# A change to a kernel

A Trainium2 kernel in Tile for eight cores. Each change is traced through the code before it is run; then its result is given, and at the end why.

## The inputs

From the reference program:

~~~python
kernel_name = 'mk_recurrent_d1_jaxref_r8_1de646'
_drawn_inputs = setup_float32
def setup_float32(seed: int=0):
    np.random.seed(seed)
    _w = jnp.asarray
    def _L0_attn_setup():
        import jax, jax.numpy as jnp
        import numpy as np
        import math
        B, S, D, H = (4, 256, 128, 16)
        DK = D // H
        key = jax.random.key(0)
        ks = jax.random.split(key, 5)
        scale = 1.0 / math.sqrt(D)
        return {'x': jax.random.normal(ks[0], (B, S, D), dtype=jnp.float32), 'Wv': jax.random.normal(ks[1], (D, D), dtype=jnp.float32) * scale, 'bv': jax.random.normal(ks[2], (D,), dtype=jnp.float32) * scale, 'Wo': jax.random.normal(ks[3], (D, D), dtype=jnp.float32) * scale, 'bo': jax.random.normal(ks[4], (D,), dtype=jnp.float32) * scale}
    _L0_attn_in = _L0_attn_setup()
    def _L0_ffn_setup():
        import jax, jax.numpy as jnp
        import numpy as np
        E = 8
        TOP_K = 2
        LN_EPS = 1e-05
        def _layernorm(x, g, b):
            mu = jnp.mean(x, axis=-1, keepdims=True)
            var = jnp.var(x, axis=-1, keepdims=True)
            return (x - mu) * jax.lax.rsqrt(var + LN_EPS) * g + b
        key = jax.random.key(0)
        ks = jax.random.split(key, 4)
        B, T, H, HF = (4, 256, 128, 256)
        s_in = 1.0 / np.sqrt(H)
        s_hid = 1.0 / np.sqrt(HF)
        return {'x': jax.random.normal(ks[0], (B, T, H), dtype=jnp.float32), 'ln_g': jnp.ones((H,), dtype=jnp.float32), 'ln_b': jnp.zeros((H,), dtype=jnp.float32), 'rW': jax.random.normal(ks[1], (H, E), dtype=jnp.float32) * s_in, 'rb': jnp.zeros((E,), dtype=jnp.float32), 'W1': jax.random.normal(ks[2], (E, H, HF), dtype=jnp.float32) * s_in, 'b1': jnp.zeros((E, HF), dtype=jnp.float32), 'W2': jax.random.normal(ks[3], (E, HF, H), dtype=jnp.float32) * s_hid, 'b2': jnp.zeros((E, H), dtype=jnp.float32)}
    _L0_ffn_in = _L0_ffn_setup()
    _d = {'L0_attn_x': _L0_attn_in['x'], 'L0_attn_Wv': _L0_attn_in['Wv'], 'L0_attn_bv': _L0_attn_in['bv'], 'L0_attn_Wo': _L0_attn_in['Wo'], 'L0_attn_bo': _L0_attn_in['bo'], 'L0_ffn_ln_g': _L0_ffn_in['ln_g'], 'L0_ffn_ln_b': _L0_ffn_in['ln_b'], 'L0_ffn_rW': _L0_ffn_in['rW'], 'L0_ffn_rb': _L0_ffn_in['rb'], 'L0_ffn_W1': _L0_ffn_in['W1'], 'L0_ffn_b1': _L0_ffn_in['b1'], 'L0_ffn_W2': _L0_ffn_in['W2'], 'L0_ffn_b2': _L0_ffn_in['b2']}
    _x0 = _d['L0_attn_x']
    _d['L0_attn_x'] = jax.random.normal(jax.random.fold_in(jax.random.key(0), 1), (4, 1024, 128), dtype=_x0.dtype)
    del _x0
    return _d
def setup_float32(seed=0):
    import zlib
    import numpy as np
    out = dict(_drawn_inputs(seed))
    spreads = {'L0_ffn_ln_g': (1.0, 0.2),
     'L0_ffn_ln_b': (0.0, 0.1),
     'L0_ffn_rb': (0.0, 0.1),
     'L0_ffn_b1': (0.0, 0.292),
     'L0_ffn_b2': (0.0, 0.1)}
    factors = {}
    for name, (base, spread) in spreads.items():
        noise = np.random.default_rng([zlib.crc32(name.encode()), seed]).standard_normal(out[name].shape)
        drawn = base * np.exp(spread * noise) if base else spread * noise
        out[name] = jnp.asarray(drawn.astype(out[name].dtype))
    for name, factor in factors.items():
        out[name] = (out[name] * factor).astype(out[name].dtype)
    return out
def setup_inputs():
    return {k: jnp.asarray(v).astype(jnp.bfloat16) for k, v in setup_float32(0).items()}
~~~

## The kernel

This version passes the check below. Lines that stand in the diff are not repeated here, as marked.

~~~python
# ... lines 1 to 3 stand in the diff
from concourse.libnrt import (
    PhysicalAddress,
    get_dma_mask_from_physical,
    logical_to_physical_core_id,
)
from concourse.kernels.custom_comms.operand import DstId, remote_transfer
BF = mybir.dt.bfloat16
F32 = mybir.dt.float32
U32 = mybir.dt.uint32
AF = mybir.ActivationFunctionType
ALU = mybir.AluOpType
AX = mybir.AxisListType
ENG = mybir.EngineType
NODE = 128
# ... lines 18 to 26 stand in the diff
    return {
        "L0_attn_x": (("core_a", "core_b"), None, None),
        "L0_attn_Wv": ("hbm", None),
        "L0_attn_bv": ("hbm",),
    }
def _phys(logical, parity):
    return logical_to_physical_core_id(logical, parity, trn_type="TRN2")
def _same_map():
    return all(_phys(c, 0) == _phys(c, 1) for c in range(NODE))
def _mask(ps, pd, n, taken=0):
    free = get_dma_mask_from_physical(ps, pd) & ~taken
    mine = [e for e in range(16) if free >> e & 1][:n]
    assert len(mine) == n
    return sum(1 << e for e in mine)
def _send(arm, rank, src, dst, sem, n, taken=0):
    lg = arm.logical % NODE
    pd = _phys(lg - lg % 8 + rank, arm.node_id_4 & 1)
    mask = _mask(arm.pa.phys, pd, n, taken)
    pa = PhysicalAddress.from_phys(pd)
    return (
        remote_transfer(
            dst_ids=[DstId(rid=pa.rid, pnc=pa.pnc)],
            dma_engine_mask=mask,
            remote_sem=sem,
            src=src,
            dst=dst,
        ),
        mask,
    )
def kernel(tc, ins, outs):
    nc = tc.nc
    out = outs[0]
    arms_n = NODE if _same_map() else 4 * NODE
    x = ins["L0_attn_x"]
    W1, W2 = ins["L0_ffn_W1"], ins["L0_ffn_W2"]
    Wo = ins["L0_attn_Wo"]
    with (
        tc.sbuf_pool(name="sb", bufs=1) as sb,
        tc.sbuf_pool(name="eb", bufs=16) as eb,
        tc.sbuf_pool(name="hb", bufs=6) as hbp,
        tc.psum_pool(name="ps", bufs=3) as ps,
        tc.psum_pool(name="pa", bufs=1) as pacc,
        tc.manual_schedule(engines={ENG.PE, ENG.Activation, ENG.DVE, ENG.Pool, ENG.SP}),
    ):
        V, G, A, P = nc.vector, nc.gpsimd, nc.scalar, nc.tensor
        def S(dtype=F32):
            return ps.tile([128, 1024 if dtype == F32 else 2048], dtype, tag="S", name="S")
        def bankA(shape, dtype=F32):
            return pacc.tile(shape, dtype, tag="A", name="bA")
# ... lines 76 to 116 stand in the diff
        for pr in range(4):
            T_t = sb.tile([128, 2 * 40 * 128], BF, name=f"T{pr}")
# ... lines 119 to 161 stand in the diff
                dst,
                lhsT=wvp[:, q, :, :].rearrange("p j k -> p (j k)"),
                rhs=xT[:, 512 * c : 512 * c + 512],
                start=True,
                stop=True,
# ... lines 167 to 187 stand in the diff
        zT = sb.tile([128, 512], F32, name="zT")
        zTb = sb.tile([128, 512], BF, name="zTb")
# ... lines 190 to 201 stand in the diff
            q, s = divmod(n, 10)
            tiles = [S(), S()]
            for j in range(4):
                o = 512 * (j % 2)
                for i, j0, w in ORDER[q][s]:
                    P.matmul(
                        tiles[j // 2][:, o : o + 128 * w],
                        lhsT=pT[q][32 * j : 32 * j + 8, 128 * i : 128 * i + 128],
                        rhs=pT[q][32 * j : 32 * j + 8, 128 * j0 : 128 * (j0 + w)],
                        start=True,
                        stop=True,
                        tile_position=(32 * j, 0),
                    )
                    o += 128 * w
            return tiles
        def exps(n, tiles):
            q, s = divmod(n, 10)
            w = 128 * sum(c[2] for c in ORDER[q][s])
            for pr in range(2):
                E = eb.tile([128, 2, 512], BF, tag="E", name="E")
                Es[n, pr] = E
                A.activation(
                    E[:, :, 0:w],
                    tiles[pr][:].rearrange("p (h n) -> p h n", h=2)[:, :, 0:w],
                    AF.Exp,
                    scale=SCALE,
                    bias=-SHIFT,
                )
        def flips(n):
            q, s = divmod(n, 10)
            i, j0, w = ORDER[q][s][0]
            if len(ORDER[q][s]) > 1:
                return
            skip = 1 if j0 == i else 0
            slot = SLOTS.index((j0 + skip, i // 4))
            for pr in range(2):
                V.transpose(
                    Ts[2 * q + pr][:, :, 4 * slot : 4 * (slot + w - skip), i % 4, :],
                    Es[n, pr][:, :, 128 * skip : 128 * w].rearrange("p h (n c) -> p h n c", c=32),
                )
        acc = {}
        def open_acc(q, which):
            t = (bankA if which == "A" else bankB)([128, 4, 8, 9])
            P.matmul(
                t[:].rearrange("p a b c -> p (a b c)"), lhsT=ident[:], rhs=zero[:],
                start=True, stop=False, skip_group_check=True,
            )
            acc[q, which] = t
        def av(n):
            q, s = divmod(n, 10)
            accA = acc[q, "A"]
            for hq in range(4):
                E, o = Es[n, hq // 2], 0
                for i, j0, w in ORDER[q][s]:
                    for j in range(j0, j0 + w):
                        P.matmul(
                            accA[:, hq, j, :],
                            lhsT=E[:, hq % 2, o : o + 128],
                            rhs=vaug[:, i, 4 * q + hq, :],
                            start=False,
                            stop=False,
                            skip_group_check=True,
                        )
                        o += 128
        def low(q, slot, heads=range(4)):
            j, gi = SLOTS[slot]
            nr = NROWS[slot]
            accB = acc[q, "B"][:].rearrange("p h (g a) k -> p h g a k", g=2)
            for hq in heads:
                for b in range(4):
                    P.matmul(
                        accB[0 : 32 * nr, hq, gi, :, :],
                        lhsT=Ts[2 * q + hq // 2][:, hq % 2, 4 * slot + b, 0:nr, :].rearrange("p i c -> p (i c)"),
                        rhs=vbd[:, 4 * (j - 1) + b, :, 4 * q + hq, :],
                        start=False,
                        stop=False,
                        skip_group_check=True,
                    )
        def spill(q):
            bsb = sb.tile([128, 4, 8, 9], BF, name=f"bsb{q}")
            V.tensor_copy(bsb[:], acc[q, "B"][:])
            acc[q, "S"] = bsb
        def merge(q):
            accA, bsb = acc[q, "A"], acc[q, "S"]
            for gi in range(2):
                for i in range(4):
                    for a in range(4):
                        P.matmul(
                            accA[:, :, 4 * gi + i, :],
                            lhsT=wsel[:, i, 96 - 32 * a : 224 - 32 * a],
                            rhs=bsb[:, :, 4 * gi + a, :],
                            start=False,
# ... lines 294 to 299 stand in the diff
            V.tensor_tensor(
                o_tok[:, 4 * q : 4 * q + 4, :, :],
                acc[q, "A"][:, :, :, 0:8],
                rec[:].to_broadcast([128, 4, 8, 8]),
                op=ALU.mult,
# ... lines 305 to 331 stand in the diff
            for a in range(4):
                for b in range(4):
                    nc.sync.dma_start(
                        out=vbd[32 * a : 32 * a + 32, :, a, :, :].rearrange(
                            "p (j b) h k -> p j b (h k)", b=4
# ... lines 337 to 349 stand in the diff
                P.transpose(pz[:, 128 * t : 128 * t + 128], zh[:, t, :], identf[:])
# ... lines 351 to 366 stand in the diff
        def route_prob():
            sm = sb.tile([128, 4, 1], F32, name="sm")
            V.tensor_reduce(sm[:], R["ex"][:], axis=AX.X, op=ALU.add)
            V.reciprocal(sm[:], sm[:])
            pr = R["pr"] = sb.tile([128, 4, 8], F32, name="pr")
            G.tensor_tensor(pr[:], R["ex"][:], b48(sm[:]), op=ALU.mult)
        tri = sb.tile([128, 8, 8], F32, name="tri")
        def route_tri():
            G.memset(tri[:], 1.0)
            G.affine_select(
                out=tri[:], in_=tri[:], pattern=[[1, 8], [-1, 8]], compare_op=ALU.is_gt, fill=0.0,
                base=0, channel_multiplier=0,
            )
        def route_cmp():
            pr = R["pr"]
            gt = R["gt"] = sb.tile([128, 4, 8, 8], F32, name="gt")
            eq = sb.tile([128, 4, 8, 8], F32, name="eq")
            mine = pr[:].rearrange("p t (e o) -> p t e o", o=1).to_broadcast([128, 4, 8, 8])
            other = pr[:].rearrange("p t (o e) -> p t o e", o=1).to_broadcast([128, 4, 8, 8])
            V.tensor_tensor(gt[:], other, mine, op=ALU.is_gt)
            V.tensor_tensor(eq[:], other, mine, op=ALU.is_equal)
            G.tensor_tensor(
                eq[:], eq[:],
                tri[:].rearrange("p (o e) f -> p o e f", o=1).to_broadcast([128, 4, 8, 8]), op=ALU.mult,
            )
            G.tensor_tensor(gt[:], gt[:], eq[:], op=ALU.add)
        def route_top():
            rank = sb.tile([128, 4, 8], F32, name="rank")
            V.tensor_reduce(rank[:], R["gt"][:], axis=AX.X, op=ALU.add)
            msk = R["msk"] = sb.tile([128, 4, 8], F32, name="msk")
            V.scalar_tensor_tensor(msk[:], rank[:], 1.5, R["pr"][:], op0=ALU.is_lt, op1=ALU.mult)
            dn = sb.tile([128, 4, 1], F32, name="dn")
            V.tensor_reduce(dn[:], msk[:], axis=AX.X, op=ALU.add)
            V.tensor_scalar(dn[:], dn[:], 1e-8, None, op0=ALU.max)
            V.reciprocal(dn[:], dn[:])
            wtok = R["wtok"] = sb.tile([128, 4, 8], BF, name="wtok")
            G.tensor_tensor(wtok[:], msk[:], b48(dn[:]), op=ALU.mult)
        def route_spread():
# ... lines 405 to 426 stand in the diff
                    slot, hq = lows[q].pop(0)
                    low(q, slot, [hq])
            def add_lows(q, *slots):
                lows[q] += [(s, h) for s in slots for h in range(4)]
            def step(n, early=None, mid=None):
                t = scores(n)
                exps(n, t)
# ... lines 434 to 442 stand in the diff
                    pv[:, i, :, :], lhsT=xT[:, 128 * i : 128 * i + 128], rhs=wvT[:], start=True, stop=True
                )
            V.tensor_tensor(
                vaug[:, :, :, 0:8],
                pv[:],
# ... lines 448 to 534 stand in the diff
                ph = W1o[e] = S()
                for u in range(2):
                    P.matmul(
                        ph[:, 512 * u : 512 * u + 512],
                        lhsT=w1_sb[:, e, 128 * u : 128 * u + 128],
                        rhs=zTb[:],
                        start=True,
                        stop=True,
                    )
            hws = {}
            def act(e):
                for u in range(2):
                    k = 2 * e + u
                    hid = hbp.tile([128, 512], BF, tag="hid", name="hid")
                    hw = hbp.tile([128, 512], BF, tag="hw", name="hw")
                    A.activation(
                        hid[:], W1o[e][:, 512 * u : 512 * u + 512], AF.Gelu, bias=cols[:, 2 + k : 3 + k]
                    )
                    eng = G if k in (2, 5, 8, 11) else V
                    eng.tensor_tensor(hw[:], hid[:], wb[:, e, :], op=ALU.mult)
                    hws[e, u] = hw
            def down(e):
                for u in range(2):
                    for t in range(4):
                        P.matmul(
                            mixt["m"][:, t, :],
                            lhsT=hws[e, u][:, 128 * t : 128 * t + 128],
                            rhs=w2_sb[:, e, u, :],
                            start=False,
# ... lines 564 to 577 stand in the diff
                start=True, stop=False, skip_group_check=True,
            )
            for t in range(4):
                P.matmul(
                    mix[:, t, :], lhsT=wT[:, 128 * t : 128 * t + 128], rhs=b2_sb[:],
                    start=False, stop=False, skip_group_check=True,
                )
# ... lines 585 to 605 stand in the diff
                s05[:], sp[:], 0.5,
                bo05[:].rearrange("p (o d) -> p o d", o=1).to_broadcast([128, 4, 128]),
                op0=ALU.mult, op1=ALU.add,
            )
            for e in range(3, 8):
                if e + 1 < 8:
                    up(e + 1)
# ... lines 613 to 620 stand in the diff
                V.tensor_tensor(u[:, h, :], mix[:, h, :], xno[:, h, :], op=ALU.add)
                A.activation(th[:, h, :], u[:, h, :], AF.Tanh, scale=0.5)
            for h in hs:
                V.tensor_tensor(u[:, h, :], u[:, h, :], s05[:, h, :], op=ALU.mult)
            for h in hs:
                V.scalar_tensor_tensor(u[:, h, :], th[:, h, :], 1.0, u[:, h, :], op0=ALU.add, op1=ALU.mult)
                V.tensor_tensor(res[:, h, :], u[:, h, :], x_own[:, h, :], op=ALU.add)
            resf = res[:].rearrange("p t d -> p (t d)")
            for arm in tc.SwitchCoreId([ENG.Pool], n=arms_n):
                rank = arm.logical % 8
                a, _ = _send(arm, 0, resf, fin[:, rank, :], cc.sems[0].sem, 8)
                cc.remote_dma_fused([a])
                if rank == 0:
                    cc.wait_inc(cc.sems[0], 64, acquire=[fin_t[:]])
            nc.sync.dma_start(
                out=out[:, :, :].rearrange("b (h p t) d -> p (b h) (t d)", h=2, t=4), in_=fin
            )
~~~

## The check

Each version is built for the chip and then run in the instruction-level simulator with its race detector on. The run must end, and the outputs must be finite and agree with the reference within bounds. A version can fail by a data race, a semaphore race, a deadlock, NaN or inf, wrong values, a read of memory that it has not written, or a refusal by the build. The simulator fills memory that was never written with NaN and refuses most reads of bytes that still belong to an earlier tile. Tile gives a tile its slot at its first write; tiles of one tag take their slots in the order in which the code first writes them, while other ready work may be reordered; a deadlock over slots is found when the kernel is built.

## Change 1, to the kernel above

~~~diff
--- before.py
+++ after.py
@@ -1,3 +1,4 @@
+import contextlib
 import math
 import concourse.bass as bass
 from concourse import masks, mybir
@@ -18,9 +19,10 @@
 EPS = 1e-5
 SCALE = 1.0 / math.sqrt(8.0)
 SHIFT = 40.0
+SAFE = 110.0
 _LO = [[(0, 0, 4)], [(1, 1, 3)], [(2, 2, 2), (3, 2, 2)]]
 _HI = [[(0, 4, 4)], [(1, 4, 4)], [(2, 4, 4)], [(3, 4, 4)], [(4, 4, 4)], [(5, 5, 3)], [(6, 6, 2), (7, 6, 2)]]
-ORDER = [_LO + _HI, _HI + _LO]
+ORDER = [_LO + _HI, _LO + _HI]
 SLOTS = [(1, 0), (2, 0), (3, 0), (4, 0), (5, 0), (6, 0), (7, 0), (5, 1), (6, 1), (7, 1)]
 NROWS = [1, 2, 2, 4, 4, 4, 4, 1, 2, 2]
 def input_shard_spec():
@@ -76,41 +78,58 @@
         def bankB(shape, dtype=F32):
             return pacc.tile(shape, dtype, tag="B", name="bB")
         x_sb = sb.tile([128, 8, 128], BF, name="x_sb")
-        xv = x[0, :, :].rearrange("(p i) d -> p i d", i=8)
-        nc.sync.dma_start(out=x_sb[:, 0:4, :], in_=xv[:, 0:4, :])
-        A.dma_start(out=x_sb[:, 4:8, :], in_=xv[:, 4:8, :])
+        for g, eng in ((0, nc.sync), (1, A)):
+            eng.dma_start(
+                out=x_sb[:, 4 * g : 4 * g + 4, :],
+                in_=x[0, 512 * g : 512 * g + 512, :].rearrange("(p t) d -> p t d", t=4),
+            )
         wv_sb = sb.tile([64, 128], BF, name="wv_sb")
         nc.sync.dma_start(out=wv_sb[:], in_=ins["L0_attn_Wv"][:, :])
         epsb = sb.tile([128, 1], F32, name="epsb")
         rows = sb.tile([32, 128], BF, name="rows")
         V.memset(rows[:], 0.0)
         V.memset(epsb[:], EPS)
-        nhalf = sb.tile([128, 8, 1], F32, name="nhalf")
-        V.memset(nhalf[:], -0.5)
+        warm = sb.tile([128, 1], F32, name="warm")
         bv = ins["L0_attn_bv"]
         for q in range(2):
             A.dma_start(
                 out=rows[q : q + 1, :].rearrange("o (j c) -> o j c", j=4)[:, :, 0:8],
                 in_=bv[32 * q : 32 * q + 32].rearrange("(o j k) -> o j k", o=1, j=4),
             )
-        warm = sb.tile([128, 1], F32, name="warm")
-        A.activation(warm[:], epsb[:], AF.Exp)
+        A.activation(warm[:], epsb[:], AF.Sqrt)
         nc.sync.dma_start(out=rows[2:18, :], in_=ins["L0_ffn_b1"][:, :].rearrange("e (u f) -> (e u) f", u=2))
         nc.sync.dma_start(out=rows[18:19, :], in_=ins["L0_ffn_ln_g"][:].rearrange("(o d) -> o d", o=1))
         nc.sync.dma_start(out=rows[19:20, :], in_=ins["L0_ffn_ln_b"][:].rearrange("(o d) -> o d", o=1))
         bvb = sb.tile([128, 64], BF, name="bvb")
         nc.sync.dma_start(out=bvb[:], in_=bv[:].partition_broadcast(128))
+        wo_sb = sb.tile([128, 128], BF, name="wo_sb")
+        rw_sb = sb.tile([128, 8], BF, name="rw_sb")
+        rbb = sb.tile([128, 8], BF, name="rbb")
+        bob = sb.tile([128, 128], BF, name="bob")
+        b2_sb = sb.tile([8, 128], BF, name="b2_sb")
+        w1_sb = sb.tile([128, 8, 256], BF, name="w1_sb")
+        w2_sb = sb.tile([128, 8, 2, 128], BF, name="w2_sb")
+        nc.sync.dma_start(out=rw_sb[:], in_=ins["L0_ffn_rW"][:, :])
+        nc.sync.dma_start(out=rbb[:], in_=ins["L0_ffn_rb"][:].partition_broadcast(128))
+        nc.sync.dma_start(out=wo_sb[:], in_=Wo[:, :])
+        nc.sync.dma_start(out=bob[:], in_=ins["L0_attn_bo"][:].partition_broadcast(128))
+        nc.sync.dma_start(out=b2_sb[:], in_=ins["L0_ffn_b2"][:, :])
         ident = sb.tile([128, 128], BF, name="ident")
         masks.make_identity(nc, ident[:])
         wvp = sb.tile([128, 2, 4, 32], BF, name="wvp")
         V.memset(wvp[:], 0.0)
+        zero = sb.tile([128, 288], BF, name="zero")
+        V.memset(zero[:], 0.0)
+        nhalf = sb.tile([128, 8, 1], F32, name="nhalf")
+        V.memset(nhalf[:], -0.5)
+        wsel = sb.tile([128, 4, 224], BF, name="wsel")
+        V.memset(wsel[:], 0.0)
         vaug = sb.tile([128, 8, 8, 9], BF, name="vaug")
         V.memset(vaug[:], 1.0)
-        zero = sb.tile([128, 288], BF, name="zero")
-        V.memset(zero[:], 0.0)
-        wsel = sb.tile([128, 4, 224], BF, name="wsel")
-        V.memset(wsel[:], 0.0)
+        pid = G.partition_id()
+        own0 = (pid % 2) * 4
         vbd_t = sb.tile([128, 28 * 4 * 72], BF, name="vbd")
+        G.memset(vbd_t[:].bitcast(U32), 0)
         vbd = vbd_t[:].rearrange("p (n a h k) -> p n a h k", a=4, h=8, k=9)
         identf = sb.tile([128, 128], F32, name="identf")
         Ts = []
@@ -119,43 +138,46 @@
             Ts.append(T_t[:].rearrange("p (h s i c) -> p h s i c", h=2, i=4, c=32))
         st = sb.tile([128, 8, 6], F32, name="st")
         mv = sb.tile([128, 8, 2], F32, name="mv")
+        sd = sb.tile([128, 8, 1], F32, name="sd")
         mr = sb.tile([128, 8, 3], F32, name="mr")
-        nmr = sb.tile([128, 8, 1], F32, name="nmr")
         v2 = sb.tile([128, 8, 1], F32, name="v2")
         xn = sb.tile([128, 8, 128], BF, name="xn")
         xT = sb.tile([128, 1024], BF, name="xT")
         cols = sb.tile([128, 32], F32, name="cols")
         wvT = sb.tile([128, 64], BF, name="wvT")
-        def stats(lo, hi):
+        def bn(lo, hi):
             for i in range(lo, hi):
                 V.bn_stats(st[:, i, :], x_sb[:, i, :])
+        def aggr(lo, hi):
+            for i in range(lo, hi):
                 V.bn_aggr(mv[:, i, :], st[:, i, :])
-            V.tensor_scalar(v2[:, lo:hi, :], mv[:, lo:hi, 1:2], EPS, None, op0=ALU.add)
-            G.tensor_tensor(mr[:, lo:hi, 1:2], v2[:, lo:hi, :], nhalf[:, lo:hi, :], op=ALU.pow)
-        stats(0, 4)
-        V.scalar_tensor_tensor(
-            nmr[:, 0:4, :], mv[:, 0:4, 0:1], -1.0, mr[:, 0:4, 1:2], op0=ALU.mult, op1=ALU.mult
-        )
+            A.activation(sd[:, lo:hi, :], mv[:, lo:hi, 1:2], AF.Sqrt, bias=epsb[:])
+        def norm(eng, i):
+            eng.tensor_scalar(
+                xn[:, i, :], x_sb[:, i, :], mv[:, i, 0:1], mr[:, i, 1:2], op0=ALU.subtract, op1=ALU.mult
+            )
         pt = S(BF)
         pw = pt[:, 1024:2048]
         P.transpose(pw[:, 0:64], wv_sb[:], ident[0:64, 0:64])
         A.copy(wvp[:, :, :, 0:8], pw[:, 0:64].rearrange("p (q j k) -> p q j k", q=2, j=4))
+        bn(0, 4)
+        aggr(0, 4)
+        bn(4, 6)
+        V.reciprocal(mr[:, 0:4, 1:2], sd[:, 0:4, :])
         A.copy(wvT[:], pw[:, 0:64])
         P.transpose(pw[:, 64:96], rows[:], ident[0:32, 0:32])
         A.copy(cols[:], pw[:, 64:96])
-        for i in range(4):
-            A.activation(xn[:, i, :], x_sb[:, i, :], AF.Identity, scale=mr[:, i, 1:2], bias=nmr[:, i, :])
+        for i, eng in enumerate((V, V, V, G)):
+            norm(eng, i)
         for i in range(4):
             P.transpose(pt[:, 128 * i : 128 * i + 128], xn[:, i, :], ident[:])
-        A.copy(xT[:, 0:512], pt[:, 0:512])
-        stats(4, 8)
-        for i in range(4, 8):
-            V.tensor_scalar(
-                xn[:, i, :], x_sb[:, i, :], mv[:, i, 0:1], mr[:, i, 1:2], op0=ALU.subtract, op1=ALU.mult
-            )
-        G.memset(vbd_t[:].bitcast(U32), 0)
-        G.tensor_copy(wsel[:, :, 96:128], ident[:].rearrange("p (i c) -> p i c", i=4))
-        G.tensor_copy(identf[:], ident[:])
+        bn(6, 8)
+        aggr(4, 8)
+        A.activation(warm[:], sd[:, 7, :], AF.Exp, scale=0.0)
+        V.tensor_copy(xT[:, 0:512], pt[:, 0:512])
+        V.reciprocal(mr[:, 4:8, 1:2], sd[:, 4:8, :])
+        norm(V, 4)
+        norm(V, 5)
         pT = [sb.tile([128, 1024], BF, name=f"pT{q}") for q in range(2)]
         def proj(dst, q, c):
             P.matmul(
@@ -167,21 +189,19 @@
             )
         pp = S()
         proj(pp[:, 0:512], 0, 0)
-        A.activation(pT[0][:, 0:512], pp[:, 0:512], AF.Identity, bias=cols[:, 0:1])
-        ptB = bankA([128, 512], BF)
-        for i in range(4):
-            P.transpose(ptB[:, 128 * i : 128 * i + 128], xn[:, 4 + i, :], ident[:])
-        V.tensor_copy(xT[:, 512:1024], ptB[:])
+        V.tensor_scalar(pT[0][:, 0:256], pp[:, 0:256], cols[:, 0:1], None, op0=ALU.add)
+        A.activation(pT[0][:, 256:512], pp[:, 256:512], AF.Identity, bias=cols[:, 0:1])
+        norm(V, 6)
+        norm(G, 7)
+        def second_half():
+            ptB = bankA([128, 512], BF)
+            for i in range(4):
+                P.transpose(ptB[:, 128 * i : 128 * i + 128], xn[:, 4 + i, :], ident[:])
+            V.tensor_copy(xT[:, 512:1024], ptB[:])
+            proj(pp[:, 512:1024], 0, 1)
+            V.tensor_scalar(pT[0][:, 512:1024], pp[:, 512:1024], cols[:, 0:1], None, op0=ALU.add)
         x_own = sb.tile([128, 4, 128], BF, name="x_own")
-        wo_sb = sb.tile([128, 128], BF, name="wo_sb")
-        rw_sb = sb.tile([128, 8], BF, name="rw_sb")
-        rbb = sb.tile([128, 8], BF, name="rbb")
-        bob = sb.tile([128, 128], BF, name="bob")
-        b2_sb = sb.tile([8, 128], BF, name="b2_sb")
-        w1_sb = sb.tile([128, 8, 256], BF, name="w1_sb")
-        w2_sb = sb.tile([128, 8, 2, 128], BF, name="w2_sb")
         mro = sb.tile([128, 4, 3], F32, name="mro")
-        mdr = nc.dram_tensor("mdr", [1024, 3], F32)
         xno = sb.tile([128, 4, 128], F32, name="xno")
         zh = sb.tile([128, 4, 128], F32, name="zh")
         rwf = sb.tile([128, 8], F32, name="rwf")
@@ -190,12 +210,12 @@
         wT = sb.tile([8, 512], BF, name="wT")
         wdr = nc.dram_tensor("wdr", [8, 512], BF)
         wb = sb.tile([128, 8, 512], BF, name="wb")
-        woT = sb.tile([64, 2, 128], BF, name="woT")
+        woT = sb.tile([32, 4, 128], BF, name="woT")
         bo05 = sb.tile([128, 128], F32, name="bo05")
         fin_t = sb.tile([128, 8 * 512], BF, name="fin")
         fin = fin_t[:].rearrange("p (r n) -> p r n", r=8)
         o_tok = sb.tile([128, 8, 8, 8], BF, name="o_tok")
-        oT = sb.tile([64, 1024], BF, name="oT")
+        oT = sb.tile([32, 8, 2, 128], BF, name="oT")
         R = {}
         Es = {}
         def scores(n):
@@ -294,6 +314,14 @@
                             stop=False,
                             skip_group_check=True,
                         )
+        def turn(q):
+            po = bankA([64, 4, 128], BF)
+            for h in range(4):
+                P.transpose(
+                    po[:, h, :], o_tok[:, 4 * q + h, :, :].rearrange("p i k -> p (i k)"), ident[:]
+                )
+            for g in range(2):
+                V.tensor_copy(oT[:, 4 * q : 4 * q + 4, g, :], po[32 * g : 32 * g + 32, :, :])
         def normalise(q):
             rec = sb.tile([128, 4, 8, 1], F32, name=f"rec{q}")
             V.reciprocal(rec[:], acc[q, "A"][:, :, :, 8:9])
@@ -305,27 +333,25 @@
             )
         def b48(ap):
             return ap.to_broadcast([128, 4, 8])
-        def own_loads():
-            V.tensor_copy(mr[:, :, 0:1], mv[:, :, 0:1])
-            V.tensor_mul(v2[:], mv[:, :, 1:2], mr[:, :, 1:2])
-            V.tensor_mul(v2[:], v2[:], mr[:, :, 1:2])
-            V.tensor_scalar(v2[:], v2[:], EPS, None, op0=ALU.add)
-            G.tensor_tensor(mr[:, :, 2:3], v2[:], nhalf[:], op=ALU.pow)
-            nc.sync.dma_start(out=mdr[:, :].rearrange("(p i) k -> p i k", i=8), in_=mr[:])
-            pid = nc.sync.partition_id()
-            hb = pid % 2
-            nc.sync.dma_start(
-                out=x_own[:], in_=x[0, bass.ds(hb * 512, 512), :].rearrange("(p t) d -> p t d", t=4)
-            )
-            nc.sync.dma_start(
-                out=mro[:], in_=mdr[bass.ds(hb * 512, 512), :].rearrange("(p t) k -> p t k", t=4)
-            )
-            nc.sync.dma_start(out=rw_sb[:], in_=ins["L0_ffn_rW"][:, :])
-            nc.sync.dma_start(out=rbb[:], in_=ins["L0_ffn_rb"][:].partition_broadcast(128))
+        def own_norm():
+            G.tensor_copy(mr[:, :, 0:1], mv[:, :, 0:1])
+            G.tensor_tensor(v2[:], mv[:, :, 1:2], mr[:, :, 1:2], op=ALU.mult)
+            G.tensor_tensor(v2[:], v2[:], mr[:, :, 1:2], op=ALU.mult)
+            G.tensor_scalar(v2[:], v2[:], EPS, 0.0, op0=ALU.add, op1=ALU.add)
+            G.tensor_tensor(v2[:], v2[:], nhalf[:], op=ALU.pow)
+            G.tensor_tensor(mr[:, :, 2:3], v2[:], mr[:, :, 1:2], op=ALU.mult)
+            G.tensor_copy(mro[:], mr[:, bass.ds(own0, 4), :])
+            G.tensor_copy(x_own[:], x_sb[:, bass.ds(own0, 4), :])
+            for t in range(4):
+                G.tensor_scalar(
+                    zh[:, t, :], x_own[:, t, :], mro[:, t, 0:1], mro[:, t, 2:3], op0=ALU.subtract, op1=ALU.mult
+                )
+        def own_rest():
+            for t in range(4):
+                G.tensor_scalar(
+                    xno[:, t, :], x_own[:, t, :], mro[:, t, 0:1], mro[:, t, 1:2], op0=ALU.subtract, op1=ALU.mult
+                )
         def late_loads():
-            nc.sync.dma_start(out=wo_sb[:], in_=Wo[:, :])
-            nc.sync.dma_start(out=bob[:], in_=ins["L0_attn_bo"][:].partition_broadcast(128))
-            nc.sync.dma_start(out=b2_sb[:], in_=ins["L0_ffn_b2"][:, :])
             nc.sync.dma_start(out=w1_sb[:], in_=W1[:, :, :].rearrange("e d f -> d e f"))
             nc.sync.dma_start(out=w2_sb[:], in_=W2[:, :, :].rearrange("e (u f) h -> f e u h", u=2))
         def spread_v():
@@ -337,13 +363,6 @@
                         )[:, :, b, :],
                         in_=vaug[32 * b : 32 * b + 32, 1:8, :, :].rearrange("p j h k -> p j (h k)"),
                     )
-        def own_norm():
-            G.tensor_copy(rwf[:], rw_sb[:])
-            for t in range(4):
-                G.tensor_scalar(
-                    xno[:, t, :], x_own[:, t, :], mro[:, t, 0:1], mro[:, t, 1:2], op0=ALU.subtract, op1=ALU.mult
-                )
-                G.tensor_scalar(zh[:, t, :], xno[:, t, :], mro[:, t, 2:3], 0.0, op0=ALU.mult, op1=ALU.add)
         def route_z():
             pz = bankB([128, 512])
             for t in range(4):
@@ -351,16 +370,31 @@
             V.tensor_scalar(zT[:], pz[:], cols[:, 18:19], cols[:, 19:20], op0=ALU.mult, op1=ALU.add)
             G.tensor_copy(zTb[:], zT[:])
         def route_logits():
-            pl = bankB([128, 4, 8])
+            pl = R["pl"] = bankB([128, 5, 8])
             for t in range(4):
                 P.matmul(pl[:, t, :], lhsT=zT[:, 128 * t : 128 * t + 128], rhs=rwf[:], start=True, stop=True)
             lg = R["lg"] = sb.tile([128, 4, 8], F32, name="lg")
             V.tensor_tensor(
-                lg[:], pl[:], b48(rbb[:].rearrange("p (o e) -> p o e", o=1)), op=ALU.add
+                lg[:], pl[:, 0:4, :], b48(rbb[:].rearrange("p (o e) -> p o e", o=1)), op=ALU.add
             )
             m = R["m"] = sb.tile([128, 4, 1], F32, name="m")
             V.tensor_reduce(m[:], lg[:], axis=AX.X, op=ALU.max)
             G.tensor_tensor(lg[:], lg[:], b48(m[:]), op=ALU.subtract)
+        sq = sb.tile([128, 64, 8], F32, name="sq")
+        over = sb.tile([128, 1], BF, name="over")
+        flag = sb.tile([1, 1], mybir.dt.int32, name="flag")
+        def check_rows():
+            vv = vaug[:, :, :, 0:8].rearrange("p i h k -> p (i h) k")
+            G.tensor_tensor(sq[:], vv, vv, op=ALU.mult)
+            for w in (4, 2, 1):
+                G.tensor_tensor(sq[:, :, 0:w], sq[:, :, 0:w], sq[:, :, w : 2 * w], op=ALU.add)
+        def check_max():
+            top = sb.tile([128, 1], F32, name="top")
+            V.tensor_reduce(top[:], sq[:, :, 0:1].rearrange("p n o -> p (n o)"), axis=AX.X, op=ALU.max)
+            V.tensor_scalar(over[:], top[:], SAFE / SCALE, None, op0=ALU.is_gt)
+        def check_flag():
+            P.matmul(R["pl"][0:1, 4, 0:1], lhsT=over[:], rhs=vaug[:, 0, 0, 8:9], start=True, stop=True)
+            V.tensor_copy(flag[:], R["pl"][0:1, 4, 0:1])
         def route_exp():
             ex = R["ex"] = sb.tile([128, 4, 8], F32, name="ex")
             A.activation(ex[:], R["lg"][:], AF.Exp)
@@ -405,22 +439,55 @@
             pwt = S(BF)
             for t in range(4):
                 P.transpose(pwt[0:8, 128 * t : 128 * t + 128], R["wtok"][:, t, :], ident[:])
-            for jl in range(2):
+            for m in range(4):
                 P.transpose(
-                    pwt[0:64, 512 + 128 * jl : 640 + 128 * jl], wo_sb[:, 64 * jl : 64 * jl + 64], ident[:]
+                    pwt[0:32, 512 + 128 * m : 640 + 128 * m], wo_sb[:, 32 * m : 32 * m + 32], ident[:]
                 )
             V.tensor_copy(wT[:], pwt[0:8, 0:512])
-            V.tensor_copy(woT[:], pwt[0:64, 512:768].rearrange("p (j e) -> p j e", j=2))
+            V.tensor_copy(woT[:], pwt[0:32, 512:1024].rearrange("p (m e) -> p m e", m=4))
             nc.sync.dma_start(out=wdr[:, :], in_=wT[:])
             nc.sync.dma_start(
                 out=wb[:].rearrange("p e n -> p (e n)"),
                 in_=wdr[:, :].rearrange("e n -> (e n)").partition_broadcast(128),
             )
             G.tensor_scalar(bo05[:], bob[:], 0.5, 0.0, op0=ALU.mult, op1=ALU.add)
-        G.memset(fin_t[:].bitcast(U32), 0)
-        with tc.collective(
-            replica_groups=[list(range(8))], shared_outs=[fin_t[:]], sems=1
-        ) as cc:
+        def fallback():
+            rv = nc.values_load(
+                flag[0:1, 0:1], engines=[ENG.PE, ENG.Activation, ENG.DVE], min_val=0, max_val=128
+            )
+            with tc.If(rv > 0):
+                for h in range(8):
+                    q, j = divmod(h, 4)
+                    for i in range(8):
+                        half = [bankA([128, 512]), bankB([128, 512])]
+                        mx = hbp.tile([128, 2], F32, tag="mx", name="mx")
+                        E = eb.tile([128, 2, 512], BF, tag="E", name="E")
+                        for c in range(2):
+                            P.matmul(
+                                half[c][:],
+                                lhsT=pT[q][32 * j : 32 * j + 8, 128 * i : 128 * i + 128],
+                                rhs=pT[q][32 * j : 32 * j + 8, 512 * c : 512 * c + 512],
+                                start=True, stop=True, tile_position=(32 * j, 0),
+                            )
+                            V.tensor_reduce(mx[:, c : c + 1], half[c][:], axis=AX.X, op=ALU.max)
+                        V.tensor_tensor(mx[:, 0:1], mx[:, 0:1], mx[:, 1:2], op=ALU.max)
+                        V.tensor_scalar(mx[:, 0:1], mx[:, 0:1], -SCALE, None, op0=ALU.mult)
+                        for c in range(2):
+                            A.activation(E[:, c, :], half[c][:], AF.Exp, scale=SCALE, bias=mx[:, 0:1])
+                        pe = bankA([128, 8, 128], BF)
+                        for k in range(8):
+                            P.transpose(pe[:, k, :], E[:, k // 4, 128 * (k % 4) : 128 * (k % 4) + 128], ident[:])
+                        ET = eb.tile([128, 8, 128], BF, tag="E", name="ET")
+                        V.tensor_copy(ET[:], pe[:])
+                        oa = bankB([128, 9])
+                        for k in range(8):
+                            P.matmul(
+                                oa[:], lhsT=ET[:, k, :], rhs=vaug[:, k, h, :], start=(k == 0), stop=(k == 7)
+                            )
+                        V.reciprocal(mx[:, 1:2], oa[:, 8:9])
+                        V.tensor_scalar(o_tok[:, h, i, :], oa[:, 0:8], mx[:, 1:2], None, op0=ALU.mult)
+                turn(0)
+        with contextlib.ExitStack() as stack:
             lows = {0: [], 1: []}
             def run_lows(q, k):
                 for _ in range(min(k, len(lows[q]))):
@@ -434,9 +501,18 @@
                 if early:
                     early()
                 flips(n)
-            step(0)
-            proj(pp[:, 512:1024], 0, 1)
-            V.tensor_scalar(pT[0][:, 512:1024], pp[:, 512:1024], cols[:, 0:1], None, op0=ALU.add)
+            def hot(q, k):
+                for _ in range(k):
+                    P.matmul(
+                        acc[q, "A"][:].rearrange("p a b c -> p (a b c)"), lhsT=zero[:, 0:128], rhs=zero[:],
+                        start=False, stop=False, skip_group_check=True,
+                    )
+            t0 = scores(0)
+            exps(0, t0)
+            second_half()
+            flips(0)
+            own_norm()
+            step(1)
             pv = bankB([128, 8, 8, 8])
             for i in range(8):
                 P.matmul(
@@ -448,87 +524,103 @@
                 bvb[:].rearrange("p (o h k) -> p o h k", o=1, h=8).to_broadcast([128, 8, 8, 8]),
                 op=ALU.add,
             )
-            own_loads()
-            step(1)
             spread_v()
             late_loads()
-            route_tri()
-            own_norm()
+            G.tensor_copy(identf[:], ident[:])
+            G.tensor_copy(rwf[:], rw_sb[:])
+            check_rows()
             q1 = bankA([128, 512])
             proj(q1[:], 1, 0)
             step(2)
             V.tensor_scalar(pT[1][:, 0:512], q1[:], cols[:, 1:2], None, op0=ALU.add)
-            q1 = bankB([128, 512])
+            route_z()
+            q1 = bankA([128, 512])
             proj(q1[:], 1, 1)
+            step(3)
+            route_tri()
+            G.tensor_copy(wsel[:, :, 96:128], ident[:].rearrange("p (i c) -> p i c", i=4))
             V.tensor_scalar(pT[1][:, 512:1024], q1[:], cols[:, 1:2], None, op0=ALU.add)
+            route_logits()
             open_acc(0, "A")
             av(0)
-            step(3)
+            check_max()
+            check_flag()
+            step(4)
+            route_exp()
             av(1)
-            route_z()
-            step(4)
             av(2)
-            route_logits()
+            route_prob()
+            hot(0, 1)
             step(5)
             av(3)
             open_acc(0, "B")
             add_lows(0, 0, 1, 2)
-            run_lows(0, 2)
-            route_exp()
+            run_lows(0, 4)
+            route_cmp()
+            hot(0, 1)
             step(6)
             av(4)
-            run_lows(0, 5)
-            route_prob()
+            run_lows(0, 4)
+            route_top()
+            hot(0, 1)
             step(7)
             av(5)
-            run_lows(0, 5)
-            route_cmp()
+            run_lows(0, 4)
+            hot(0, 1)
             step(8)
             av(6)
-            add_lows(0, 3, 4, 5, 6)
-            route_top()
-            run_lows(0, 4)
+            route_spread()
+            hot(0, 2)
             step(9)
             av(7)
-            add_lows(0, 7)
-            run_lows(0, 7)
+            add_lows(0, 3, 4, 5, 6)
+            run_lows(0, 8)
+            own_rest()
             step(10)
             av(8)
-            add_lows(0, 8, 9)
-            run_lows(0, 7)
+            add_lows(0, 7)
+            run_lows(0, 10)
             step(11)
             av(9)
+            add_lows(0, 8, 9)
             run_lows(0, 40)
             spill(0)
             step(12)
             merge(0)
             normalise(0)
+            G.memset(fin_t[:].bitcast(U32), 0)
+            cc = stack.enter_context(
+                tc.collective(replica_groups=[list(range(8))], shared_outs=[fin_t[:]], sems=1)
+            )
             step(13)
+            turn(0)
             open_acc(1, "A")
             open_acc(1, "B")
             av(10)
-            route_spread()
             step(14)
             av(11)
             av(12)
+            add_lows(1, 0, 1, 2)
+            run_lows(1, 4)
             step(15)
             av(13)
+            run_lows(1, 4)
+            hot(1, 1)
+            step(16)
+            av(14)
+            run_lows(1, 4)
+            hot(1, 1)
+            step(17)
+            av(15)
             add_lows(1, 3, 4, 5, 6)
             run_lows(1, 4)
-            step(16)
-            av(14)
-            add_lows(1, 7)
-            run_lows(1, 6)
-            step(17)
-            av(15)
-            add_lows(1, 8, 9)
-            run_lows(1, 6)
+            hot(1, 1)
             step(18)
             av(16)
-            run_lows(1, 7)
+            run_lows(1, 8)
             step(19)
             av(17)
-            add_lows(1, 0, 1, 2)
+            add_lows(1, 7, 8, 9)
             run_lows(1, 40)
             W1o, mixt = {}, {}
             def up(e):
@@ -564,14 +656,15 @@
                             stop=False,
                             skip_group_check=True,
                         )
-            up(0)
             av(18)
             spill(1)
-            up(1)
             av(19)
-            act(0)
             merge(1)
             normalise(1)
+            fallback()
+            up(0)
+            up(1)
+            act(0)
             mix = mixt["m"] = bankB([128, 4, 128])
             P.matmul(
                 mix[:].rearrange("p t d -> p (t d)"), lhsT=ident[:], rhs=zero[:, 0:1].to_broadcast([128, 512]),
@@ -585,21 +678,16 @@
             up(2)
             act(1)
             down(0)
-            po = bankA([64, 1024], BF)
-            for i in range(8):
-                P.transpose(
-                    po[:, 128 * i : 128 * i + 128], o_tok[:, i, :, :].rearrange("p i k -> p (i k)"), ident[:]
-                )
-            V.tensor_copy(oT[:], po[:])
+            turn(1)
             up(3)
             act(2)
             down(1)
             sp = bankA([128, 4, 128])
-            oTr = oT[:].rearrange("k (p t j) -> k t j p", t=4, j=2)
+            oTf = oT[:].rearrange("k h g p -> k (h g p)").rearrange("k (p t m) -> k t m p", t=4, m=4)
             for t in range(4):
-                for jl in range(2):
+                for m in range(4):
                     P.matmul(
-                        sp[:, t, :], lhsT=oTr[:, t, jl, :], rhs=woT[:, jl, :], start=(jl == 0), stop=(jl == 1)
+                        sp[:, t, :], lhsT=oTf[:, t, m, :], rhs=woT[:, m, :], start=(m == 0), stop=(m == 3)
                     )
             s05 = sb.tile([128, 4, 128], F32, name="s05")
             V.scalar_tensor_tensor(
@@ -613,8 +701,8 @@
                 act(e)
                 down(e - 1)
             down(7)
-            u = sb.tile([128, 4, 128], F32, name="u")
-            th = sb.tile([128, 4, 128], F32, name="th")
+            u = zh
+            th = zT[:].rearrange("p (t d) -> p t d", t=4)
             res = sb.tile([128, 4, 128], BF, name="res")
             hs = [slice(0, 2), slice(2, 4)]
             for h in hs:
~~~

### Trace

1. The hunks in order.
 - `ORDER` becomes `_LO + _HI` for both q. `SAFE` is new.
 - `x_sb` loads as two 512-token halves. The small weights load earlier. Memsets move; `pid`/`own0` come from Pool.
 - rstd becomes ACT `Sqrt` plus DVE `reciprocal`, with new `sd`. `norm` is split over V and G.
 - The first projection is evacuated by V and A; `second_half` uses bank A.
 - `woT`/`oT` are reshaped, and `turn` is new.
 - `own_loads` becomes `own_norm`/`own_rest` on Pool.
 - `pl` grows to 5 rows. New are `sq`, `over`, `flag` and `fallback` with `tc.If`.
 - The step schedule, `hot`, the late collective entry, and the aliases `u = zh` and `th = zT` follow.

2. Token layout. Chunk i=4g+t, partition p now holds token 512g+4p+t. Attention sums over all keys, so one permutation shared by `pT` and `vaug` is harmless; both come from `xT`. `x_own = x_sb[:, ds(own0,4)]` with own0 = 0 or 4 gives 512·hb+4p+t, the same rows that the removed `"(p t) d -> p t d"` load gave.

3. Does the output projection follow that layout? A head's flat index is 8·token+k, so the output row is 64h + token//16 and the column is 8·(token%16)+k. With token=512g+4p+t the row is 64h+32g+p//4 and the column is 32(p%4)+8t+k. `turn` transposes `(i k)` to rows 8i+k and copies rows 32g..32g+31 into `oT[:, h, g, :]`, so the row inside is 8t+k. The flat column is 256h+128g+p; divided by 4 it is 64h+32g+p//4, and the remainder is m=p%4. `woT[:, m]` is the transpose of `wo_sb[:, 32m:32m+32]`. First trip (h=0, g=0, p=0): row 0, m=0. Last (7, 1, 127): 448+32+31=511, m=3. The mapping agrees.

4. `ORDER` for q=1 against `flips` and `low`. Step 10 (0,0,4): skip 1, slots 0-2, row 0. Step 11 (1,1,3): slots 1-2, row 1. Step 12 has two chunks and returns. Slots 0,1,2 need 1,2,2 rows: filled, and added after step 14. Steps 13-16 fill slots 3-6, four rows each; they are added after step 17. Step 17 (4,4,4) fills slots 7-9 row 0, step 18 fills 8-9 row 1; these are added after step 19. For q=0, slots 3-6 are filled by steps 3-6 and added after 9; slots 8 and 9 after 11. Nothing unwritten in `Ts` is read.

5. rstd chain. `aggr` writes `mv`, ACT writes `sd` = sqrt(var+EPS) with `bias=epsb[:]`, V takes the reciprocal into `mr[...,1:2]`, and `norm` reads it. Elements 0-3 come first, 4-7 before `norm(V, 4)`. The `warm` Exp reads `sd[:,7]`, written by `aggr(4, 8)`; scale 0 gives 1. `own_norm` computes (var·r²+EPS)^-0.5·r and multiplies (x-mean), which equals the old `xno` times `mr[2]`. `nhalf` is set earlier.

6. Is there a PSUM collision on `pp`? V reads `pp[:,0:256]` and A reads `pp[:,256:512]`, both in the same 2 KiB bank. The Trainium skill says that two engines reading one bank and quadrant at once collide. Both accesses are on the same Tile tensor, where same-bank pairs of two engines are serialised by bank-level dependencies. Closed.

7. S slots (3). `pt`, `pp`, t0a are written first; t0b needs `pt`, whose last reader is `V.tensor_copy(xT[:,0:512])`, issued before. `scores(0)` reads only columns 0-511 of `pT[0]`. `second_half` then finishes `pp`, and `step(1)` can take slots. `step(3)` is the first to read columns 512-1023, written by then.

8. Banks A and B, one slot each. A: `ptB`, q1 first half (read after step 2), q1 second half (read after step 3), acc(0,A) until `normalise(0)`, `turn(0)`, acc(1,A) until `normalise(1)`, fallback, `turn(1)`, `sp`. B: `pv`, `pz`, `pl` through `check_flag`, acc(0,B) until `spill(0)`, acc(1,B) until `spill(1)`, fallback, `mix`. Each tile's last reader stands before the next tile's first write. PSUM total is 3·2+1+1=8 banks.

9. E slots: 16 hold eight steps. Step 8 needs step 0, read by `av(0)` after step 3; step 19 needs step 11, read by `av(11)` after step 14. The fallback's E and ET come after `av(19)`. No cycle.

10. `check_flag` writes `pl[0:1,4,0:1]` with `start=True`. That clears bits, not data, of the bank; `pl[:,0:4]` was complete. `vaug[:,0,0,8:9]` is ones from the memset, since only 0:8 is overwritten. `over` and `sq` are written before use; the (i h) merge is legal because 8·9=72. |v|² would have to exceed 110·2.83=311, while eight near-unit-variance values reach a few tens. The flag is 0 and the branch is skipped.

11. Inside the If: `half` uses A and B, `pe` takes A after the exponentials, `oa` takes B, and `turn(0)` takes A last. Only PE, ACT and DVE work there, matching `engines=`. `pe` is 2048 bytes. Do later waits count on skipped increments? Tile schedules an If as one unit and owns the semaphores; no hand-written increment sits inside. How it lowers this is not printed.

12. `hot` adds zero·zero, 288 columns, only between `open_acc` and `merge`; the sums are unchanged.

13. Pool legality. The new G operations touch SBUF only: `mr`, `x_sb`, `vaug`, `sq`. Dynamic slices use Pool's own register. In `turn`, V copies PSUM partitions 32-63 to SBUF 0-31 with one input, starting on a quadrant boundary.

14. `u = zh`: the last `zh` reader is `route_z`. `th` over `zT`: the last readers are `zTb` and the logits. Tile tracks both write-after-read pairs. SBUF: `oT` +2048, `woT` +512, `sq` +2048, `u` and `th` -4096; growth is small.

15. Collective. `G.memset(fin_t)` precedes `tc.collective`, as before; the send and `wait_inc` of 64 keep their text. `own_rest` writes `xno` before the final add.

16. The layout, slots, banks and writers all check. The riskiest new access is the If with pool tiles inside an open collective; it is closed only by Tile's handling of If as a unit. The split `pp` read is closed by bank dependencies. The forecast is a pass, with residual risk in the build of the conditional or in a hang around it.

Verdict before the run: it passes the check (chance of passing: 75 in 100).

### Result

The version passed the check.

## Why change 1 passed

A near version failed with a data race:

~~~text
concourse.bass_interp.WorkerRaceCondition: Worker process crashed during simulation: 1 (exit code 1)
Worker 1 raised bass_rust.RaceCondition: Multi-core race on fin_231: prior op issued by core 0, current op issued by core 4 (detected on core 0)
WRITE(fin_231) without proper synchronization with prior op WRITE(fin_231) which is core 0 Pool instruction #43, but this WRITE is only synchronized with core 0 Pool instructions through #9.
Prior Instruction I-888 :  PL Memset wait:S[DMAHOSTGEN0_88]>=16 out=[dt.uint32@fin_231_set:[[2048, 128], [1, 2048]]] mode=Const constant=0  update:S[Pool_88]++1 layer=timed_kernel
[cut]
~~~

From that version to this one:

~~~diff
--- before.py
+++ after.py
@@ -1,2 +1,3 @@
+import contextlib
 import math
 import concourse.bass as bass
@@ -487,7 +488,5 @@
                         V.tensor_scalar(o_tok[:, h, i, :], oa[:, 0:8], mx[:, 1:2], None, op0=ALU.mult)
                 turn(0)
-        with tc.collective(
-            replica_groups=[list(range(8))], shared_outs=[fin_t[:]], sems=1
-        ) as cc:
+        with contextlib.ExitStack() as stack:
             lows = {0: [], 1: []}
             def run_lows(q, k):
@@ -591,4 +590,7 @@
             normalise(0)
             G.memset(fin_t[:].bitcast(U32), 0)
+            cc = stack.enter_context(
+                tc.collective(replica_groups=[list(range(8))], shared_outs=[fin_t[:]], sems=1)
+            )
             step(13)
             turn(0)
~~~

The riskiest place is `fin_t`. Each core zeroes it with `G.memset(fin_t[:].bitcast(U32), 0)`, and every core later writes its own slot on core 0 through `_send(arm, 0, resf, fin[:, rank, :], ...)`. A sender must therefore know that core 0's memset is finished.

What gives that order here is the place of entry: `cc = stack.enter_context(tc.collective(..., shared_outs=[fin_t[:]], sems=1))` stands directly after the memset.

The near version entered `with tc.collective(` before the steps, while the memset stood after `normalise(0)`, inside the open collective. Its message names the pair: core 0's Pool memset, instruction #43 (I-888), against a write to `fin_231` issued by core 4, which was synchronized with core 0's Pool only through #9. #9 is likely the point that the early entry covered.

The rule, drawn from the message and the differing lines, is that entering the collective orders peers' writes after what the core did to the shared buffer before entry, not after what it does later. `cc.wait_inc(cc.sems[0], 64, acquire=[fin_t[:]])` cannot help. It makes core 0's own later reads and writes of `fin_t` wait for the count, and it holds back no peer's write. The kernel before the change also had the memset directly before `with tc.collective(`.

The trace in hindsight. The forecast was right. Step 15 decided it: it puts the memset ahead of `tc.collective`. It does not say why that order matters, and step 16 ranks the If as the riskiest access instead.



Step 11 rested on an unprinted lowering ("How it lowers this is not printed"). The pass settles that the conditional builds and that the run ends with it inside the open collective. The arithmetic inside the branch is likely not run, since step 10 estimates the flag as 0. Step 6's reliance on bank dependencies for `pp` held in the simulator; on the chip it is not run.

To carry over. When a change moves the clearing of a shared collective output or the entry into `tc.collective`, check that each core's clear still stands before the entry, because peers' remote writes were ordered only after work that preceded it.
